# Latent attention with rotary keys, then int8 feed-forward and layer norms

A Trainium2 kernel in raw Bass, and a series of changes to it. Each change is traced through the code, then its result is given.

Sixteen heads times two query halves give 32 passes, run as 16 pairs. The Tensor engine writes score blocks into two PSUM slots (banks 0-3 and 4-5), and the Scalar engine takes their exponentials into a ring of 24 SBUF blocks. The Vector engine handles three key tiles per pass through bank 6 with a polynomial, and normalises the sums that gather in bank 7. The Pool engine adds biases (`add_ffn_bias` writes `Z` from `Y`), the Sync engine moves the heads, and a slower attention runs under `If(bad == 1)` when a range test fails. Projection, norm, rounding, feed-forward and a second norm follow (half 0's projection and norm run inside pairs 9 to 11), and explicit semaphore counts order all engines.

## The inputs

The reference program's inputs, by name, type and shape:

~~~text
L0_attn_x: float32 [1, 4096, 256]
L0_attn_Wd_q_w: float32 [256, 128]
L0_attn_Wd_q_b: float32 [128]
L0_attn_Wu_q_w: float32 [128, 256]
L0_attn_Wu_q_b: float32 [256]
L0_attn_Wq_r_w: float32 [128, 256]
L0_attn_Wq_r_b: float32 [256]
L0_attn_Wk_r_w: float32 [256, 256]
L0_attn_Wk_r_b: float32 [256]
L0_attn_Wd_kv_w: float32 [256, 128]
L0_attn_Wd_kv_b: float32 [128]
L0_attn_Wu_k_w: float32 [128, 256]
L0_attn_Wu_k_b: float32 [256]
L0_attn_Wu_v_w: float32 [128, 256]
L0_attn_Wu_v_b: float32 [256]
L0_attn_Wo_w: float32 [256, 256]
L0_attn_Wo_b: float32 [256]
L0_ffn_weight_int8: int8 [256, 256]
L0_ffn_weight_scale: float32 [256, 1]
L0_ffn_bias: float32 [256]
~~~

## The kernel

This version passes the check below. Parts that the changes do not touch are left out, as marked.

~~~python
import numpy as np
import concourse.bass as bass
from concourse import mybir
from contextlib import ExitStack
S = 4096
D = 256
DQ = 128
H = 16
HD = D // H
EPS = 1e-5
SCALE = 1.0 / float(np.sqrt(np.float32(H + DQ + DQ)))
CH = 512
NCH = S // CH
HALF = S // 2
TH = HALF // 128
NT = 2 * H
PAIRS = NT // 2
KT = S // 128
QB = HALF // CH
BATCHES1 = ((TH, 22), (22, 28), (28, KT))
BATCHES2 = ((0, 12), (12, 22), (22, KT))
UPPER = KT // 2
BY_VECTOR = (15, 30, 31)
ORDER = [(kt, j) for n in range(14) for j in range(QB) for kt in (n, UPPER + n)] + [(14, j) for j in range(QB)]
assert len(ORDER) == (KT - len(BY_VECTOR)) * QB
SLOT_BANKS = ((0, 4), (4, 2))
D_BANK, OT = 6, 7
UNIT_BLOCKS = sum(n for _, n in SLOT_BANKS)
UNITS = 4
RING = UNITS * UNIT_BLOCKS
def make_groups():
    groups = []
    for par in range(2):
        left = list(ORDER)
        while left:
            n = SLOT_BANKS[len(groups) % 2][1]
            groups.append((par, left[:n]))
            left = left[n:]
    return groups
GROUPS = make_groups()
NG = len(GROUPS)
CYCLES = 2 * len(BY_VECTOR)
STEPS_A_CYCLE = NG // CYCLES
assert NG % 2 == 0 and NG == CYCLES * STEPS_A_CYCLE
BLOCK_STEPS = (0, 3, 6, 9)
AHEAD = 2
def group_place(g):
    return g // 2 % UNITS * UNIT_BLOCKS + g % 2 * SLOT_BANKS[0][1]
PLACE = {(par, kt, j): group_place(g) + n for g, (par, blocks) in enumerate(GROUPS) for n, (kt, j) in enumerate(blocks)}
def make_values():
    ready = []
    for g, (par, blocks) in enumerate(GROUPS):
        ready += [(g, par, kt) for kt, j in blocks if [b for b in ORDER if b[0] == kt][-1] == (kt, j)]
    for c in range(CYCLES):
        ready.append((STEPS_A_CYCLE * c + 6, c // len(BY_VECTOR), BY_VECTOR[c % len(BY_VECTOR)]))
    at = [[] for _ in range(NG)]
    earliest = 3
    for par in range(2):
        step = earliest
        for g, _, kt in sorted(r for r in ready if r[1] == par):
            step = max(step, g)
            while step < NG - 1 and (step % 2 == 0 or len(at[step]) == 2):
                step += 1
            at[min(step, NG - 1)].append((par, kt))
        earliest = step + 2
    return at
VALUES = make_values()
VALUE_ORDER = [v for at in VALUES for v in at]
assert [par for par, _ in VALUE_ORDER] == [0] * KT + [1] * KT
def value_count(par, kt):
    return VALUE_ORDER.index((par, kt)) + 1
def group_needs(g):
    mine = {group_place(g) + n for n in range(len(GROUPS[g][1]))}
    need = None
    for back in range(1, 2 * NG):
        pair, other = divmod(g - back, NG)
        par, blocks = GROUPS[other]
        for n, (kt, _) in enumerate(blocks):
            if group_place(other) + n in mine:
                mine.discard(group_place(other) + n)
# ... lines 81 to 85 left out
HK = 3 * HD
PROJECT_PAIR = 9
STATS_PAIR = 10
NORM_PAIR = 11
KR = 6 * HD
KM = KR + 3
K_SCALE = 2.0 ** 6
Q_SCALE = float(np.float32(SCALE / np.log(2.0) * 2.0 ** 8))
UNIT = 2.0 ** 14
EXP_SCALE = float(np.float32(np.log(2.0) / UNIT))
SHIFT_K = -(2.0 ** 7)
LOWEST = -126.0 * UNIT
TO_BITS = 2.0 ** 23 / UNIT
LEAD = 0.013534166053898067
POLY = [float(np.float32(c / LEAD)) for c in
        (0.50996422, 0.31201605, 0.16661336, -0.0021252)]
V_SCALE = float(np.float32(LEAD / 2))
THETA = (np.float32(10000.0) ** (np.float32(-2.0) * np.arange(D // 2, dtype=np.float32))
         / np.float32(D // 2)).astype(np.float32)
TURNED = 32
assert not THETA[TURNED // 2:].any()
FRACTION = 0.55
SUM_LOW = 2.0 ** -88
SUM_HIGH = 2.0 ** 90
SHIFT_MOST = 126.0 / (1.0 - FRACTION) * FRACTION * UNIT / -SHIFT_K
SQUARE_MOST = 6.0e4 ** 2
MAGIC = 1.5 * 2.0 ** 23
W_DQ, W_DKV, W_KR, W_UK, W_QR, W_UQ, W_UV, W_O, W_END = np.cumsum(
    [0, 2 * DQ, 2 * DQ, 2 * D, D, D, D, D, 2 * D]).tolist()
B_DQ, B_DKV, B_KR, B_UK, B_QR, B_UQ, B_UV, B_END = 0, 1, 2, 4, 6, 8, 10, 12
def build(nc, xT_d, x_d, w_d, bias_d, rows_d, tab_d, sel_d, ident_d, w8_d, out_d,
# ... lines 117 to 121 left out
    ALU = mybir.AluOpType
    ACT = mybir.ActivationFunctionType
    AX = mybir.AxisListType.X
    ds = bass.ds
    ctx = ExitStack()
    with ctx:
        def sb(name, shape, dt):
            return ctx.enter_context(nc.sbuf_tensor(name, shape, dt))
        def sem(name):
            return ctx.enter_context(nc.semaphore(name))
        def dram(name, shape, dt):
            return nc.dram_tensor(name, shape, dt).ap()
# ... lines 134 to 203 left out
        C = {n: [cut((2 * m + p) * K1, (2, CH)) for p in range(2)] for m, n in enumerate("kq")}
        A = {n: [cut(4 * K1 + (2 * m + p) * CH, (CH,)) for p in range(2)] for m, n in enumerate("kq")}
        B = {n: [cut(6 * K1 + (2 * m + p) * CH, (CH,))[0:TURNED, :] for p in range(2)] for m, n in enumerate("kq")}
# ... lines 207 to 211 left out
        V = arena[:, 22 * K1:30 * K1].rearrange("p (h t r) -> p h t r", h=H, r=HD)
        P = arena[:, 0:RING * CH]
# ... lines 214 to 217 left out
        Y = cut(22 * K1, (KT, D))
# ... lines 219 to 221 left out
        Z = [ctkv[:, :].rearrange("p (t n) -> p t n", n=D), cut(4 * K1, (TH, D))]
# ... lines 223 to 228 left out
        def heads_out(half, k, at, n, rows=slice(0, 128)):
            if half == 0:
                return ctkv[rows, k * HALF + at:k * HALF + at + n]
            return (bits, mantissa)[k][rows, at:at + n]
        PS = ctx.enter_context(nc.psum_tensor("PS", [128, 8 * CH], fp32))
        def bank(b, n=1):
            return PS[:, b * CH:(b + n) * CH]
# ... lines 236 to 325 left out
        NSTEP = 7
        EV0, ST0, RP0 = 8, 16, 12
        GRP = 8
        STEPS = 8
        ROPE = 6
        E0 = EV0 + GRP * NCH
        VALUE_BANKS = [4, 5, 6, 7, 4, 5, 6, 7, 0, 1, 2, 3, 4, 5, 6, 7]
        PER_PAIR = CYCLES * QB
# ... lines 334 to 345 left out
        def load_shift(sp, s, t, par):
            for half in range(2):
                sp.dma_start(Qst[par][64 * half + HK:64 * half + HK + 1, :], m_rows[ds(t, 1), :]).then_inc(s, 16)
        STACK_INC = 10 * 16
        def load_values(sp, s, t, par):
            sp.dma_start(Vh[par][:, :, 0:HD],
                         v_dram[ds(t % H, 1), :, :].rearrange("a p (t r) -> (a p) t r", r=HD)).then_inc(s, 16)
        def load_thirds(sp, s, t):
            h = t % H
            def head_rows(src, at, first, n, copies):
                part = src[first:first + n, ds(at, 1), :, :].rearrange("a h r c -> (a h) r c")
                return part if n == copies else part.broadcast_to([copies, HD, part.shape[2]])
            first = 0
            for n in (3, 2, 1):
                sp.dma_start(K3[HD * first:HD * (first + n), :], head_rows(k3_rows, h, 0, n, n)).then_inc(s, 16)
                sp.dma_start(Q3[HD * first:HD * (first + n), :], head_rows(q3_rows, t, 3 - n, 1, n)).then_inc(s, 16)
                first += n
        def store_head(sp, a, t, count, par):
            sp.wait_ge(a.norm, NORM0 + NSTEP * count + 5)
            for j in range(QB):
                sp.dma_start(o_rows[ds(t, 1), :, j * CH:(j + 1) * CH].rearrange("a r c -> (a r) c"),
                             o_norm[par][32 * j:32 * j + HD, :]).then_inc(a.out[par], 16)
        def attention_sync(sp, a, first, end):
            with sp.Fori(first, end) as i:
                for par in range(2):
                    sp.wait_ge(a.qk, QK0 + NG * i + NG // 2 * (par + 1))
                    load_stack(sp, a.stack[par], 2 * i + 2 + par, par)
                    load_shift(sp, a.stack[par], 2 * i + 2 + par, par)
                    store_head(sp, a, 2 * i + par, 2 * i + par, par)
                    load_values(sp, a.vh[par], 2 * i + 2 + par, par)
        def load_heads(sp, a, half, parts):
            for par in range(2):
                sp.wait_ge(a.out[par], 1 + 16 * QB * (PAIRS // 2 if half == 0 else PAIRS - 1))
            for k, rows in parts:
                sp.dma_start(heads_out(half, k, 0, HALF, rows),
                             o_dram[half, k * 128 + rows.start:k * 128 + rows.stop, :]).then_inc(a.heads[half], 16)
        EVERY, MOST = slice(0, 128), slice(0, 128 - 2 * HD)
        def last_heads(sp, a):
            for par in range(2):
                first = 128 - (2 - par) * HD
                sp.wait_ge(a.norm, NORM0 + NSTEP * (NT - 2 + par) + 5)
                for j in range(QB):
                    sp.dma_start(heads_out(1, 1, j * CH, CH, slice(first, first + HD)),
                                 o_norm[par][32 * j:32 * j + HD, :]).then_inc(a.last, 16)
        def attention_tensor(pe, a):
            def score_block(out, par, kt, j):
                low = 64 * (kt // UPPER)
                at = kt % UPPER * 128
                return nc.tensor.matmul(out, Kst[par][low:low + HK + 1, at:at + 128],
                                        Qst[par][low:low + HK + 1, j * CH:(j + 1) * CH], start=True, stop=True)
            def scores(g):
                par, blocks = GROUPS[g]
                for k, (kt, j) in enumerate(blocks):
                    last = score_block(bank(SLOT_BANKS[g % 2][0] + k), par, kt, j)
                last.then_inc(a.qk, 1)
            def block(n, par, kt, j):
                pe.wait_ge(b_bits, n)
                score_block(bank(D_BANK), par, kt, j).then_inc(b_qk, 1)
            def cycle_block(i, c, j):
                after, of = divmod(c + AHEAD, CYCLES)
                par = of // len(BY_VECTOR)
                if of % len(BY_VECTOR) == 0 and j == 0:
                    pe.wait_ge(a.stack[par], STACK_INC * (i + after + 1))
                block(PER_PAIR * i + QB * (c + AHEAD) + j, par, BY_VECTOR[of % len(BY_VECTOR)], j)
            def values(i, par, kt):
                if VALUE_ORDER.index((par, kt)) == KT * par:
# ... lines 412 to 414 left out
                if vector:
                    c = BY_VECTOR.index(kt) + par * len(BY_VECTOR)
                    pe.wait_ge(b_exp, CYCLES * i + c + 1)
                first, last_kt = VALUE_ORDER[KT * par][1], VALUE_ORDER[KT * par + KT - 1][1]
# ... lines 419 to 424 left out
            def project_step(n):
                pe.wait_ge(b_bits, PER_PAIR * PROJECT_PAIR + QB * AHEAD + 3 * n + 1)
                for k in range(2):
                    last = project_tile(2 * n + k, PS[:, D_BANK * CH + k * D:D_BANK * CH + (k + 1) * D])
                last.then_inc(a.proj, 1)
            def pair(i, more=True, project=False):
                for s in range(NG):
                    c, at = divmod(s, STEPS_A_CYCLE)
                    pe.wait_ge(a.exp, NG * i + s + 1)
                    if s + 2 < NG:
                        scores(s + 2)
                    elif more:
                        scores(s + 2 - NG)
                    if at in BLOCK_STEPS and (more or c + AHEAD < CYCLES):
                        n = QB * c + BLOCK_STEPS.index(at)
                        if project and n and (n - 1) % 3 == 0:
                            pe.wait_ge(a.added, (n - 1) // 3 + 1)
                        cycle_block(i, c, BLOCK_STEPS.index(at))
                    if project and at - 1 in BLOCK_STEPS:
                        n = QB * c + BLOCK_STEPS.index(at - 1)
                        if n % 3 == 0:
                            if n == 0:
                                pe.wait_ge(a.heads[0], 16 * 2)
                                pe.wait_ge(a.yb, KT)
                            project_step(n // 3)
                    for par, kt in VALUES[s]:
                        values(i, par, kt)
            pe.wait_ge(a.stack[0], STACK_INC)
            scores(0)
            scores(1)
            for n in range(QB * AHEAD):
                kt, j = BY_VECTOR[n // QB], n % QB
                if n == 0:
                    score_block(bank(D_BANK), 0, kt, j).then_inc(b_qk, 1)
                else:
                    block(n, 0, kt, j)
            bias_out()
            with nc.Fori(0, PROJECT_PAIR, engines=(pe.engine,), hint_back_edge=True) as i:
                pair(i)
            pair(PROJECT_PAIR, project=True)
            with nc.Fori(PROJECT_PAIR + 1, PAIRS - 1, engines=(pe.engine,), hint_back_edge=True) as i:
                pair(i)
            pair(PAIRS - 1, more=False)
        def bias_out():
            for k in range(2):
                last = nc.tensor.matmul(PS[:, OT * CH:OT * CH + D], bv_wide[:, k, :],
                                        w[:, W_O + k * D:W_O + (k + 1) * D], start=k == 0, stop=k == 1)
            last.then_inc(s_bo, 1)
        def project_tile(t, out, cs=(0, 1), starts=True, stops=True):
            for c in cs:
                last = nc.tensor.matmul(out, heads_out(t // TH, c, t % TH * 128, 128),
                                        w[:, W_O + c * D:W_O + (c + 1) * D], start=c == 0 and starts, stop=c == 1 and stops)
            return last
        PROJECT = (5, 6, 7)
        def project_half(pe, a, half):
            pe.wait_ge(a.heads[half], 16 * 2)
            for g in range(TH // 2):
                n = TH // 2 * half + g
                if g >= len(PROJECT):
                    pe.wait_ge(a.added, n - len(PROJECT) + 1)
                for k in range(2):
                    at = PROJECT[g % len(PROJECT)] * CH + k * D
                    last = project_tile(2 * n + k, PS[:, at:at + D])
                last.then_inc(a.proj, 1)
            pe.wait_ge(a.added, TH // 2 * (half + 1))
        def serial_attention_tensor(pe, a):
            with pe.Fori(0, NT) as t:
                pe.wait_ge(a.stack[0], 7 * 16 * (t + 1))
                pe.wait_ge(a.vh[0], 16 * (t + 1))
                for kt in range(KT):
                    pe.wait_ge(a.exp, 1 + KT * t + kt)
                    for j in range(QB):
                        last = nc.tensor.matmul(bank(j), K3[0:KM, kt * 128:(kt + 1) * 128],
                                                Q3[0:KM, j * CH:(j + 1) * CH], start=True, stop=True)
                    last.then_inc(a.qk, 1)
                    pe.wait_ge(a.exp, 1 + KT * t + kt + 1)
# ... lines 501 to 504 left out
                                                Vh[0][:, kt, :], P3[:, j * CH:(j + 1) * CH],
                                                start=kt == 0, stop=kt == KT - 1)
                    last.then_inc(a.pv, 1)
        def serial_attention_scalar(act, a):
            with act.Fori(0, NT) as t:
                for kt in range(KT):
                    act.wait_ge(a.qk, QK0 + KT * t + kt + 1)
                    act.wait_ge(a.pv, PV0 + KT * t + kt)
                    nc.scalar.activation(P3, bank(0, QB), ACT.Exp, scale=EXP_SCALE,
                                         bias=small[:, 8 + (kt in BY_VECTOR):9 + (kt in BY_VECTOR)]).then_inc(a.exp, 1)
        def serial_attention_vector(dve, a):
            with dve.Fori(0, NT // 2) as i:
                for par in range(2):
                    norm(dve, a, 2 * i + par, i, par)
        def serial_attention_sync(sp, a):
            def one(t, par):
                sp.wait_ge(a.qk, QK0 + KT * t)
                load_thirds(sp, a.stack[0], t)
                sp.dma_start(Q3[KR:KM, :],
                             m3_rows[:, ds(t, 1), :].rearrange("a b c -> a (b c)")).then_inc(a.stack[0], 16)
                sp.wait_ge(a.pv, PV0 + KT * t)
                load_values(sp, a.vh[0], t, 0)
                store_head(sp, a, t, t, par)
            for t in range(NT // 2):
                one(t, t % 2)
            load_heads(sp, a, 0, ((0, EVERY), (1, EVERY)))
            for t in range(NT // 2, NT):
                one(t, t % 2)
            for par in range(2):
                sp.wait_ge(a.out[par], 1 + 16 * QB * PAIRS)
            for k in range(2):
                sp.dma_start(heads_out(1, k, 0, HALF), o_dram[1, k * 128:(k + 1) * 128, :]).then_inc(a.heads[1], 16)
        def add_tiles(dve, a, n, b):
            y2 = Y[:, 2 * n:2 * n + 2, :]
            dve.wait_ge(a.proj, n + 1)
            nc.vector.tensor_tensor(y2, bank(b).rearrange("p (a b) -> p a b", a=2), y2, ALU.add).then_inc(a.added, 1)
        def add_half(dve, a, half):
            for g in range(TH // 2):
                add_tiles(dve, a, TH // 2 * half + g, PROJECT[g % len(PROJECT)])
        def tile_stats(s, n):
            for t in (2 * n, 2 * n + 1):
                nc.vector.bn_stats(bn[:, t, :], Y[:, t, :]).then_inc(s, 1)
        def tile_moments(s, n):
            for t in (2 * n, 2 * n + 1):
                nc.vector.bn_aggr(mv[:, t, :], bn[:, t, :]).then_inc(s, 1)
        def stats(dve, a, tiles):
            for t in tiles:
                nc.vector.bn_stats(bn[:, t, :], Y[:, t, :]).then_inc(a.bn, 1)
            dve.wait_ge(a.bn, tiles[-1] + 1)
            for t in tiles:
                nc.vector.bn_aggr(mv[:, t, :], bn[:, t, :]).then_inc(a.mv, 1)
        def deviation(s, first, end):
            nc.scalar.activation(rstd[:, first:end], mv[:, first:end, 1], ACT.Sqrt, bias=small[:, 6:7]).then_inc(s, 1)
        def inverse(dve, s, count, first, end):
            nc.vector.reciprocal(rstd[:, first:end], rstd[:, first:end]).then_inc(s, 1)
            dve.wait_ge(s, count + 1)
            nc.vector.scalar_tensor_tensor(out=nmr[:, first:end], in0=mv[:, first:end, 0], scalar=-1.0,
                                           in1=rstd[:, first:end], op0=ALU.mult, op1=ALU.mult).then_inc(s, 1)
        def norm_by_vector(s, tiles):
            for t in tiles:
                nc.vector.tensor_scalar(Y[:, t, :], Y[:, t, :], rstd[:, t:t + 1], nmr[:, t:t + 1],
                                        ALU.mult, ALU.add).then_inc(s, 1)
        def norm_by_scalar(s, tiles):
            for t in tiles:
                nc.scalar.activation(Y[:, t, :], Y[:, t, :], ACT.Identity, bias=nmr[:, t:t + 1],
                                     scale=rstd[:, t:t + 1]).then_inc(s, 1)
        def largest(s, q):
            nc.vector.tensor_reduce(absmax[:, q:q + 1], Y[:, 8 * q:8 * q + 8, :].rearrange("p t n -> p (t n)"),
                                    AX, ALU.max, apply_absolute_value=True).then_inc(s, 1)
        def add_out_bias(s):
            for t in range(KT):
                nc.gpsimd.tensor_tensor(Y[:, t, :], Y[:, t, :], bo, ALU.add).then_inc(s, 1)
        def add_ffn_bias(s, half, first=0, end=TH):
            for t in range(first, end):
                nc.gpsimd.tensor_tensor(Z[half][:, t, :], Y[:, TH * half + t, :], fb, ALU.add).then_inc(s, 1)
        VECTOR_ROUNDS = 7
        def scale_and_round(engine, part, s, done):
            q = qf[:, part * 1024:(part + 1) * 1024]
            engine.tensor_scalar(q, Y[:, 4 * part:4 * part + 4, :].rearrange("p t n -> p (t n)"), xs[:, 1:2], -128.0,
                                 ALU.mult, ALU.max).then_inc(s, 1)
            engine.wait_ge(s, done + 1)
            engine.tensor_scalar(q, q, 127.0, MAGIC, ALU.min, ALU.add).then_inc(s, 1)
        def attention_scalar(act, a, first, end):
            with act.Fori(first, end) as i:
                waited = -2 * KT
                for g in range(NG):
                    need = group_needs(g)
                    act.wait_ge(a.qk, QK0 + NG * i + g + 1)
                    if need > waited:
                        act.wait_ge(a.pv, PV0 + 2 * KT * i + need)
                        waited = need
                    k, at = len(GROUPS[g][1]), group_place(g)
                    nc.scalar.activation(P[:, at * CH:(at + k) * CH], bank(SLOT_BANKS[g % 2][0], k),
                                         ACT.Exp, scale=EXP_SCALE).then_inc(a.exp, 1)
        def norm(dve, a, count, i, par):
            base = NORM0 + NSTEP * count
            dve.wait_ge(a.pv, PV0 + KT * count + KT)
            nc.vector.tensor_copy(o_raw, bank(OT)).then_inc(a.norm, 1)
            dve.wait_ge(a.norm, base + 1)
            nc.vector.transpose(turned, o_raw).then_inc(a.norm, 1)
            dve.wait_ge(a.norm, base + 2)
            sums = turned.rearrange("p (b r) -> p b r", r=32)[:, :, HD]
            nc.vector.reciprocal(sum_inv[:, :], sums).then_inc(a.norm, 1)
            dve.wait_ge(a.norm, base + 3)
            nc.vector.transpose(row_inv.rearrange("p (b r) -> p b r", r=32),
                                sum_inv[:, :].unsqueeze(2).to_broadcast([128, few, 32])).then_inc(a.norm, 1)
            dve.wait_ge(a.out[par], 1 + 16 * QB * i)
            dve.wait_ge(a.norm, base + 4)
            nc.vector.tensor_tensor(o_norm[par], o_raw, row_inv, ALU.mult).then_inc(a.norm, 1)
            nc.vector.scalar_tensor_tensor(out=sums_ok[:, :], in0=sums, scalar=sum_low,
                                           in1=sums_ok[:, :], op0=ALU.is_ge, op1=ALU.mult).then_inc(a.norm, 1)
            dve.wait_ge(a.norm, base + 6)
            nc.vector.scalar_tensor_tensor(out=sums_ok[:, :], in0=sums, scalar=SUM_HIGH,
                                           in1=sums_ok[:, :], op0=ALU.is_le, op1=ALU.mult).then_inc(a.norm, 1)
            dve.wait_ge(a.norm, base + 7)
        def block_bits(dve, n, j):
            dve.wait_ge(b_qk, n + 1)
            nc.vector.tensor_scalar(bits[:, j * CH:(j + 1) * CH].bitcast(int32), bank(D_BANK), LOWEST, TO_BITS,
                                    ALU.max, ALU.mult).then_inc(b_bits, 1)
# ... lines 624 to 630 left out
        def poly_step(dve, n, c, j, used=None):
# ... lines 632 to 638 left out
            else:
# ... lines 640 to 643 left out
                last.then_inc(b_exp if j == 3 else b_poly, 1)
        def attention_vector(dve, a, first, end, hooks={}, more=True):
            def pair(i, more=True, hooks={}):
                for c in range(CYCLES):
                    loads = more or c + AHEAD < CYCLES
                    works = more or c + AHEAD - 1 < CYCLES
                    n = CYCLES * i + c + AHEAD - 1
                    of = (c + AHEAD - 1) % CYCLES
                    before = (c + AHEAD - 3) % CYCLES
                    used = PV0 + 2 * KT * (i + (c + AHEAD - 3) // CYCLES) + value_count(
                        before // len(BY_VECTOR), BY_VECTOR[before % len(BY_VECTOR)])
                    for j in range(QB):
                        if loads:
                            if j == 0:
                                dve.wait_ge(b_split, 2 * (n + 1))
                            block_bits(dve, QB * (n + 1) + j, j)
                        if works:
                            poly_step(dve, n, of, j, used)
                        if QB * c + j in hooks:
                            hooks[QB * c + j]()
                    if loads:
                        split_bits(dve, n + 1)
                    if c == CYCLES // 2 - 1:
                        norm(dve, a, 2 * i, i, 0)
                norm(dve, a, 2 * i + 1, i, 1)
# ... lines 669 to 673 left out
        def vector_begins(dve):
            for n in range(AHEAD):
                if n:
                    dve.wait_ge(b_split, 2 * n)
                for j in range(QB):
                    block_bits(dve, QB * n + j, j)
                if n:
                    for j in range(QB):
                        poly_step(dve, n - 1, n - 1, j)
                split_bits(dve, n)
        block_ = ctx.enter_context(nc.Block())
        @block_.sync
        def _(sp):
            def load_x(c, par):
                sp.dma_start(xT[par], xT_d[:, ds(c * CH, CH)].rearrange("(k p) c -> p k c", k=2)).then_inc(s_x[par], 16)
            def load_tables(c, par):
                sp.dma_start(tab[par], tab_d[:, :, ds(c * CH, CH)]).then_inc(s_tab[par], 16)
# ... lines 691 to 702 left out
                def chunk_of(dst):
                    return dst.rearrange("(k p) c -> p k c", k=2)
                def q_chunk(src):
                    return src[ds(half, 1), :, ds((2 * ii + par) * CH, CH)].rearrange("a f c -> (a f) c")
# ... lines 707 to 716 left out
            def next_chunk(c, par):
                sp.wait_ge(s_mm, GRP * c + 5)
                load_x(c + 2, par)
                sp.wait_ge(s_rope, RP0 + ROPE * (c + 1))
                load_tables(c + 2, par)
# ... lines 722 to 734 left out
            for par in range(2):
                load_stack(sp, fast.stack[par], par, par)
            sp.wait_ge(s_shift, 1)
            for par in range(2):
                for half in range(2):
                    sp.dma_start(Qst[par][64 * half + HK:64 * half + HK + 1, :],
                                 shift[par:par + 1, 0:HALF]).then_inc(fast.stack[par], 16)
            for half in range(2):
                sp.wait_ge(s_shift, half + 1)
                sp.dma_start(m_dram[half, :, :], shift[:, half * HALF:(half + 1) * HALF]).then_inc(s_m, 16)
            sp.wait_ge(s_ev, E0 + KT // 2)
# ... lines 746 to 748 left out
            sp.wait_ge(s_v0, 2)
            sp.dma_start(Y, x_d.rearrange("(t p) n -> p t n", p=128)).then_inc(fast.y, 16)
            attention_sync(sp, fast, 0, PAIRS // 2)
            load_heads(sp, fast, 0, ((0, EVERY), (1, EVERY)))
            attention_sync(sp, fast, PAIRS // 2, PAIRS - 1)
            sp.wait_ge(b_exp, CYCLES * PAIRS)
            load_heads(sp, fast, 1, ((0, EVERY), (1, MOST)))
            last_heads(sp, fast)
# ... lines 757 to 759 left out
            with sp.If(bad == 1):
# ... lines 761 to 774 left out
                                    dst = k3_dram[part, :, ds(c * CH, CH)]
                                else:
                                    dst = q3_dram[part, half, :, cc * CH:(cc + 1) * CH]
                                sp.dma_start(dst.rearrange("(k p) c -> p k c", k=2), thirds[part]).then_inc(t_out, 16)
                sp.wait_ge(t_out, 1 + 48 * 2 * NCH)
                with sp.Fori(0, NT) as t:
                    sp.wait_ge(g_out, 1 + 16 * t)
                    load_thirds(sp, g_in, t)
                    sp.wait_ge(g_m, 1 + 4 * t + 4)
                    sp.dma_start(m3_rows[:, ds(t, 1), :].rearrange("a b (q j) -> (b q) a j", j=128),
                                 gpart[:, :, :]).then_inc(g_out, 16)
                sp.wait_ge(g_out, 1 + 16 * NT)
                sp.wait_ge(t_rows, 1)
                sp.wait_ge(e_fin, 12)
                sp.wait_ge(e_zv, 4)
                sp.wait_ge(fast.zb, TH)
                sp.dma_start(Y, x_d.rearrange("(t p) n -> p t n", p=128)).then_inc(full.y, 16)
                serial_attention_sync(sp, full)
                sp.wait_ge(full.heads[1], 16 * 2)
            def store(ready, count, first, end):
                sp.wait_ge(ready, count)
                sp.dma_start(out_d[first * 128:end * 128, :].rearrange("(t p) n -> p t n", p=128),
                             Y[:, first:end, :]).then_inc(e_out, 16)
            for first, end in ((0, 4), (4, 8), (8, 12), (12, 17)):
                store(e_fa, end, first, end)
            store(e_fv, 4, 22, 26)
            store(e_fa, 22, 17, 22)
            store(e_fv, 8, 26, KT - 2)
            store(e_fa, 24, KT - 2, KT)
            sp.wait_ge(e_out, 16 * 8)
        @block_.tensor
        def _(pe):
            pe.wait_ge(s_w, 48)
            def project(e, out_bank, lhsT, rhs):
                for k, (l, r) in enumerate(zip(lhsT, rhs)):
                    last = nc.tensor.matmul(bank(out_bank), l, r, start=k == 0, stop=k == len(lhsT) - 1)
                last.then_inc(s_mm, 1)
            with pe.Fori(0, NCH // 2) as i:
                for par in range(2):
                    c = 2 * i + par
# ... lines 815 to 817 left out
                    def wcut(at, k=0, width=0, lo=0):
                        return w[:, at + k * width + lo:at + k * width + lo + 128]
                    def group(e, lhsT, rhs):
                        pe.wait_ge(s_ev, EV0 + GRP * (c - 1) + e + 1)
                        project(e, e, lhsT, rhs)
# ... lines 823 to 833 left out
            def make_values(first, end, evacuated):
                for n in range(first, end):
                    pe.wait_ge(s_ev, E0 + evacuated[n - first])
                    for k in range(2):
                        kt = 2 * n + k
                        at = VALUE_BANKS[n] * CH + k * D
                        last = nc.tensor.matmul(PS[:, at:at + D], ctkv[:, kt * 128:(kt + 1) * 128],
                                                w[:, W_UV:W_UV + D], start=True, stop=True)
                    last.then_inc(s_mm, 1)
            def lengths(n, half, first_bank):
                for c in range(NCH // 2):
                    for k in range(2):
                        at = half * HALF + c * CH
                        last = nc.tensor.matmul(PS[0:H, (first_bank + c) * CH:(first_bank + c + 1) * CH], sel[:, k, :],
                                                sq[n][:, k, at:at + CH], start=k == 0, stop=k == 1)
                last.then_inc(s_len, 1)
            DONE = ST0 + STEPS * NCH
            pe.wait_ge(s_const, 1)
# ... lines 852 to 863 left out
            lengths("q", 1, 0)
            pe.wait_ge(s_shift, 1)
            pe.wait_ge(s_range, 1)
            make_values(12, 16, (12, 12, 12, 12))
            pe.wait_ge(s_shift, 2)
            pe.wait_ge(s_range, 2)
            pe.wait_ge(s_ev, E0 + 16)
# ... lines 871 to 873 left out
            attention_tensor(pe, fast)
            pe.wait_ge(fast.exp, NG * PAIRS)
            pe.wait_ge(fast.heads[1], 16 * 2)
            for t in range(TH, KT):
                if t == KT - 2:
                    pe.wait_ge(fast.norm, NORM0 + NSTEP * (NT - 1) + 1)
                if t % 2 == 0:
                    nc.tensor.matmul(bank(t % TH // 2), identb[0:1, :], zero_row[:, :], start=True, stop=False)
# ... lines 882 to 888 left out
            pe.wait_ge(s_bad, 2)
            nc.tensor.matmul(PS[0:1, 0:1], small[:, 1:2], ones[:, 0:1], start=True, stop=True).then_inc(s_count, 1)
            pe.wait_ge(s_flag, 1)
            bad = pe.value_load(flag[0:1, 0:1], min_val=0, max_val=1)
            with pe.If(bad == 1):
                with pe.Fori(0, NT) as t:
# ... lines 895 to 903 left out
                    nc.tensor.transpose(PS[0:H, 0:128], gmax[:, :], ident[:, :]).then_inc(g_tr, 1)
                pe.wait_ge(g_m, 1 + 4 * NT)
                pe.wait_ge(fast.added, KT // 2)
                pe.wait_ge(t_rows, 1)
                serial_attention_tensor(pe, full)
                pe.wait_ge(full.yb, KT)
                pe.wait_ge(full.norm, NORM0 + NSTEP * (NT - 1) + 1)
                project_half(pe, full, 0)
                project_half(pe, full, 1)
# ... lines 913 to 915 left out
            pe.wait_ge(e_sc, 3)
            nc.tensor.matmul(PS[:, CH:CH + 2], ones[0:1, :], small[0:1, 4:6], start=True, stop=True).then_inc(e_t2, 1)
            def transposes(n):
                pe.wait_ge(e_qi, n + 1)
# ... lines 920 to 947 left out
        def _(act):
# ... lines 949 to 987 left out
            def shifts(half, first_bank):
                act.wait_ge(s_len, 3 + half)
                act.wait_ge(s_dve, ST0 + STEPS * NCH + 4)
                nc.scalar.activation(shift[:, half * HALF:(half + 1) * HALF],
                                     PS[0:H, first_bank * CH:first_bank * CH + HALF], ACT.Sqrt,
                                     scale=kmax[:, 3:4]).then_inc(s_shift, 1)
            values_out(0, 8)
            nc.scalar.activation(xs[:, 0:1], small[:, 6:7], ACT.Sqrt)
# ... lines 996 to 1051 left out
        def _(pool):
# ... lines 1053 to 1057 left out
            for p in range(2):
                for kt in BY_VECTOR:
                    nc.gpsimd.memset(Vh[p][:, kt, HD:2 * HD], V_SCALE).then_inc(s_ones, 1)
            pool.wait_ge(s_ones, 2 + 2 * len(BY_VECTOR))
            with pool.Fori(0, NCH // 2) as i:
                for par in range(2):
# ... lines 1064 to 1099 left out
        def _(dve):
# ... lines 1101 to 1133 left out
            nc.vector.tensor_copy(sel[:, :, :], sel32[:, :, :]).then_inc(s_const, 1)
            with dve.Fori(0, NCH // 2) as i:
                for par in range(2):
                    c = 2 * i + par
# ... lines 1138 to 1148 left out
                        nc.vector.tensor_copy(hi[m], x[m]).then_inc(s_dve, 1)
                    for m, n in enumerate("kq"):
                        dve.wait_ge(s_dve, base + 3 + m)
                        nc.vector.tensor_tensor(sq[n][:, :, cols], hi[m], hi[m], ALU.mult).then_inc(s_dve, 1)
                    for m in range(2):
                        nc.vector.tensor_tensor(lo[m], x[m], hi[m], ALU.subtract).then_inc(s_dve, 1)
            base = ST0 + STEPS * NCH
            for half in range(2):
                dve.wait_ge(s_len, half + 1)
                nc.vector.reduce_max(kmax[:, half:half + 1], PS[0:H, half * HALF:(half + 1) * HALF], AX).then_inc(s_dve, 1)
            dve.wait_ge(s_dve, base + 2)
            nc.vector.tensor_tensor(kmax[:, 2:3], kmax[:, 0:1], kmax[:, 1:2], ALU.max).then_inc(s_dve, 1)
            dve.wait_ge(s_dve, base + 3)
            nc.vector.tensor_scalar(kmax[:, 3:4], kmax[:, 2:3], FRACTION ** 2 / SHIFT_K ** 2, None, ALU.mult).then_inc(s_dve, 1)
            for half, first in ((0, 4), (1, 0)):
                dve.wait_ge(s_shift, half + 1)
                nc.vector.reduce_max(kmax[:, 4 + half:5 + half], PS[0:H, first * CH:first * CH + HALF], AX).then_inc(s_range, 1)
            nc.vector.memset(sums_ok[:, :], 1.0).then_inc(s_sums, 1)
            vector_begins(dve)
            dve.wait_ge(s_bo, 1)
            nc.vector.tensor_tensor(bo, PS[:, OT * CH:OT * CH + D], bo, ALU.add).then_inc(s_bo2, 1)
            def check_range():
                dve.wait_ge(s_range, 2)
                for n in range(3):
                    nc.vector.tensor_scalar(range_ok[:, n:n + 1], kmax[:, (2, 4, 5)[n]:(2, 4, 5)[n] + 1],
                                            SQUARE_MOST, None, ALU.is_le).then_inc(s_range, 1)
                dve.wait_ge(s_range, 5)
                nc.vector.tensor_tensor(kmax[:, 4:5], kmax[:, 4:5], kmax[:, 5:6], ALU.max).then_inc(s_range, 1)
                dve.wait_ge(s_range, 6)
                nc.vector.tensor_tensor(kmax[:, 4:5], kmax[:, 4:5], kmax[:, 3:4], ALU.mult).then_inc(s_range, 1)
                dve.wait_ge(s_range, 7)
# ... lines 1180 to 1200 left out
            def first_norms(n):
# ... lines 1202 to 1207 left out
                else:
                    dve.wait_ge(fast.z, TH)
                    largest(fast.am, n - 8)
            attention_vector(dve, fast, 0, PROJECT_PAIR)
            adds = {3 * n: lambda n=n: add_tiles(dve, fast, n, D_BANK) for n in range(8)}
            attention_vector(dve, fast, PROJECT_PAIR, STATS_PAIR, {**adds, 22: check_range, 23: ffn_weights})
            dve.wait_ge(fast.added, TH // 2)
            attention_vector(dve, fast, STATS_PAIR, NORM_PAIR, {n: lambda n=n: first_stats(n) for n in range(9)})
            attention_vector(dve, fast, NORM_PAIR, NORM_PAIR + 1, {2 * n + 2: lambda n=n: first_norms(n) for n in range(10)})
            attention_vector(dve, fast, NORM_PAIR + 1, PAIRS - 1)
            attention_vector(dve, fast, PAIRS - 1, PAIRS, more=False)
            nc.vector.tensor_reduce(small[:, 0:1], sums_ok[:, :], AX, ALU.min).then_inc(s_bad, 1)
            dve.wait_ge(s_bad, 1)
# ... lines 1221 to 1243 left out
            with dve.If(bad == 1):
                with dve.Fori(0, 2) as half:
                    for n in range(NCH):
# ... lines 1247 to 1257 left out
                        nc.vector.tensor_copy(thirds[2], rest).then_inc(t_step, 1)
                with dve.Fori(0, NT) as t:
                    for qt in range(HALF // 128):
                        dve.wait_ge(g_s, HALF // 128 * t + qt + 1)
# ... lines 1262 to 1284 left out
                for q in range(2):
                    largest(full.am, q)
                dve.wait_ge(full.zb, TH)
            dve.wait_ge(fast.am, 2)
            dve.wait_ge(e_fin, 8)
# ... lines 1290 to 1295 left out
            dve.wait_ge(e_t1, 1)
            nc.vector.reduce_max(small[0:1, 3:4], PS[0:1, 0:128], AX).then_inc(e_sc, 1)
            dve.wait_ge(e_sc, 1)
            nc.vector.tensor_scalar(small[0:1, 4:5], small[0:1, 3:4], 1.0 / 127.0, EPS,
                                    ALU.mult, ALU.max).then_inc(e_sc, 1)
            dve.wait_ge(e_sc, 2)
            nc.vector.reciprocal(small[0:1, 5:6], small[0:1, 4:5]).then_inc(e_sc, 1)
            dve.wait_ge(e_t2, 1)
            nc.vector.tensor_copy(xs[:, :], PS[:, CH:CH + 2]).then_inc(e_sc, 1)
            dve.wait_ge(e_sc, 4)
            for n in range(VECTOR_ROUNDS):
                scale_and_round(nc.vector, n, e_qf, 2 * n)
            for g in range(KT // 2 + 2):
                if g < KT // 2:
                    dve.wait_ge(e_ff, g + 1)
                    if g % (TH // 2) == 0:
                        dve.wait_ge((fast.zb, e_zb)[g // (TH // 2)], TH)
                    first = 2 * g
                    nc.vector.scalar_tensor_tensor(out=Y[:, first:first + 2, :],
                                                   in0=bank(4 + g % 4).rearrange("p (a b) -> p a b", a=2),
                                                   scalar=xs[:, 0:1], in1=Z[first // TH][:, first % TH:first % TH + 2, :],
                                                   op0=ALU.mult, op1=ALU.add).then_inc(e_y2, 1)
                if 1 <= g <= KT // 2:
                    dve.wait_ge(e_y2, g)
                    tile_stats(e_bn2, g - 1)
                if g >= 2:
                    dve.wait_ge(e_bn2, 2 * g - 2)
                    tile_moments(e_mv2, g - 2)
                for b, (first, end) in enumerate(BATCHES2):
                    if 2 * g == end + 4:
                        dve.wait_ge(e_sd2, b + 1)
                        inverse(dve, e_rs2, 2 * b, first, end)
# ... lines 1328 to 1331 left out
_A = "L0_attn_"
_F = "L0_ffn_"
def kernel(**inputs):
    import concourse.bacc as bacc
    from concourse.bass_utils import run_bass_kernel_spmd
    def get(name):
        return np.asarray(inputs[name])
    def fold(m):
        return m.reshape(-1, 128, m.shape[1]).transpose(1, 0, 2).reshape(128, -1)
    def columns(b):
        return b.reshape(-1, 128).T
    x = get(_A + "x").reshape(S, D)
    angle = (np.arange(S, dtype=np.float32)[None, :] * np.repeat(THETA[:TURNED // 2], 2)[:, None]).astype(np.float32)
    sign = np.tile(np.float32([-1, 1]), TURNED // 2)[:, None]
# ... lines 1346 to 1365 left out
    for name, a in arrays.items():
        given[name + "_dram"] = a = np.ascontiguousarray(a)
        args.append(nc.dram_tensor(name + "_dram", a.shape, mybir.dt.from_np(a.dtype), kind="ExternalInput").ap())
    args.append(nc.dram_tensor("out", (S, D), mybir.dt.float32, kind="ExternalOutput").ap())
# ... lines 1370 to 1373 left out
~~~

## The check

Each version is built for the chip and then run in the instruction-level simulator with its race detector on. The run must end, and the outputs must be finite and agree with the reference within bounds. A version can fail by a data race (a PSUM bank conflict among them), a semaphore race, a deadlock, NaN or inf, wrong values, a read of memory that it has not written, or a refusal by the build. The simulator fills memory that was never written with NaN and refuses most reads of bytes that still belong to an earlier tile.

## Change 1, to the kernel above

This one passes the check and is taken as given; some later changes start from it.

~~~diff
--- before.py
+++ after.py
@@ -59,9 +59,8 @@
         step = earliest
         for g, _, kt in sorted(r for r in ready if r[1] == par):
             step = max(step, g)
-            while step < NG - 1 and (step % 2 == 0 or len(at[step]) == 2):
-                step += 1
             at[min(step, NG - 1)].append((par, kt))
+            step += 1
         earliest = step + 2
     return at
 VALUES = make_values()
@@ -459,10 +458,10 @@
                 else:
                     block(n, 0, kt, j)
             bias_out()
-            with nc.Fori(0, PROJECT_PAIR, engines=(pe.engine,), hint_back_edge=True) as i:
+            with pe.Fori(0, PROJECT_PAIR) as i:
                 pair(i)
             pair(PROJECT_PAIR, project=True)
-            with nc.Fori(PROJECT_PAIR + 1, PAIRS - 1, engines=(pe.engine,), hint_back_edge=True) as i:
+            with pe.Fori(PROJECT_PAIR + 1, PAIRS - 1) as i:
                 pair(i)
             pair(PAIRS - 1, more=False)
         def bias_out():
@@ -787,8 +786,8 @@
                 sp.wait_ge(t_rows, 1)
                 sp.wait_ge(e_fin, 12)
                 sp.wait_ge(e_zv, 4)
+                sp.dma_start(Y, x_d.rearrange("(t p) n -> p t n", p=128)).then_inc(full.y, 16)
                 sp.wait_ge(fast.zb, TH)
-                sp.dma_start(Y, x_d.rearrange("(t p) n -> p t n", p=128)).then_inc(full.y, 16)
                 serial_attention_sync(sp, full)
                 sp.wait_ge(full.heads[1], 16 * 2)
             def store(ready, count, first, end):
~~~

## Change 2, on top of change 1

~~~diff
--- before.py
+++ after.py
@@ -1160,7 +1160,7 @@
             dve.wait_ge(s_dve, base + 3)
             nc.vector.tensor_scalar(kmax[:, 3:4], kmax[:, 2:3], FRACTION ** 2 / SHIFT_K ** 2, None, ALU.mult).then_inc(s_dve, 1)
             for half, first in ((0, 4), (1, 0)):
-                dve.wait_ge(s_shift, half + 1)
+                dve.wait_ge(s_len, 3 + half)
                 nc.vector.reduce_max(kmax[:, 4 + half:5 + half], PS[0:H, first * CH:first * CH + HALF], AX).then_inc(s_range, 1)
             nc.vector.memset(sums_ok[:, :], 1.0).then_inc(s_sums, 1)
             vector_begins(dve)
@@ -1307,8 +1307,8 @@
             for g in range(KT // 2 + 2):
                 if g < KT // 2:
                     dve.wait_ge(e_ff, g + 1)
-                    if g % (TH // 2) == 0:
-                        dve.wait_ge((fast.zb, e_zb)[g // (TH // 2)], TH)
+                    if g == TH // 2:
+                        dve.wait_ge(e_zb, TH)
                     first = 2 * g
                     nc.vector.scalar_tensor_tensor(out=Y[:, first:first + 2, :],
                                                    in0=bank(4 + g % 4).rearrange("p (a b) -> p a b", a=2),
~~~

The change makes the Vector engine's range reduce_max calls wait on s_len instead of s_shift, and removes the final loop's wait on fast.zb at g equal to 0. Two things are to be checked: whether each reduce_max is ordered against the shifts activation on the same PSUM banks, and whether add_ffn_bias's writes of Z[0] are ordered before the final scalar_tensor_tensor reads them.

`shifts` on the Scalar engine waits for `s_len` at 3 + half and for `s_dve` at `ST0 + STEPS * NCH + 4`, which is 16 + 64 + 4 = 84. It then reads `PS[0:H, ...]` over HALF columns, four banks. On the Vector engine the two key maxima, the `tensor_tensor` and the `tensor_scalar` into `kmax[:, 3:4]` raise `s_dve` from 80 to 84. The next Vector instruction is the half-0 `reduce_max` over banks 4 to 7, partitions 0 to 15, now held only by `s_len` 3.

The increment that releases the activation therefore precedes the reduce, and the reduce counts on `s_range`, which `shifts` does not await. Two engines read bank 4 in one quadrant with no order. The Trainium skill's PSUM page counts reads against reads as a collision that raises an error and returns wrong data.

In the final loop, of the waits on the writers of `Z`, only `e_zb` at g = 8 remains, so the reads of `Z[0]` at g = 0 to 7 lose `fast.zb`. That is a second fault, met later because the loop follows all 16 attention pairs.

Verdict: it fails with a data race.

Result: the version failed with a data race.

~~~text
PsumBankConflict: PSUM bank conflict (core 0): Activation READ(PS) and the earlier DVE READ(PS) both use PSUM bank 4, partitions 0-31, and nothing orders them: the earlier instruction is DVE instruction #83 and engine Activation is only synchronized with DVE instructions through #82. Two engines may not access one 2048-byte PSUM bank within the same 32-partition quadrant at the same time, reads included and whether or not their bytes overlap (here partitions 0-15 on DVE and 0-15 on Activation): the bank is one single-ported RAM per partition and the hardware does not arbitrate. On trn2 the NEFF runs to completion and NRT reports TRAINIUM_NC_ERROR_TYPE_PSUM_COLLISION (NRT_EXEC_COMPLETED_WITH_ERR, code 1004), a colliding read can return corrupted data and a colliding Activation or DVE write is mostly dropped; measured for every pairing of a PE write, an Activation read or write and a DVE read or write in one block, clean across quadrants and across banks. Order the two with a semaphore wait, or put them on different banks. (neuron-cc's scheduler fences such pairs, in a pass concourse does not run; Tile serializes the accesses to each PSUM bank.)
[cut]
~~~

## Change 3, on top of change 1

~~~diff
--- before.py
+++ after.py
@@ -786,8 +786,8 @@
                 sp.wait_ge(t_rows, 1)
                 sp.wait_ge(e_fin, 12)
                 sp.wait_ge(e_zv, 4)
+                sp.wait_ge(fast.zb, TH)
                 sp.dma_start(Y, x_d.rearrange("(t p) n -> p t n", p=128)).then_inc(full.y, 16)
-                sp.wait_ge(fast.zb, TH)
                 serial_attention_sync(sp, full)
                 sp.wait_ge(full.heads[1], 16 * 2)
             def store(ready, count, first, end):
@@ -1307,8 +1307,8 @@
             for g in range(KT // 2 + 2):
                 if g < KT // 2:
                     dve.wait_ge(e_ff, g + 1)
-                    if g % (TH // 2) == 0:
-                        dve.wait_ge((fast.zb, e_zb)[g // (TH // 2)], TH)
+                    if g == TH // 2:
+                        dve.wait_ge(e_zb, TH)
                     first = 2 * g
                     nc.vector.scalar_tensor_tensor(out=Y[:, first:first + 2, :],
                                                    in0=bank(4 + g % 4).rearrange("p (a b) -> p a b", a=2),
~~~

The change puts the wait on fast.zb back in front of the fallback reload of Y, and removes the Vector engine's wait on fast.zb at g equal to 0 in the final loop. Two things are to be checked: whether the fallback reload of Y follows every earlier access to Y, and whether the remaining waits order add_ffn_bias's writes of Z[0] before scalar_tensor_tensor reads them on both paths.

`add_ffn_bias` reads `Y[:, TH * half + t, :]` and increments once per tile, 16 times for half 0. `sp.wait_ge(fast.zb, TH)` now stands ahead of the reload's `dma_start`, so those 16 Pool reads are complete before `Y` is overwritten. The reload is not where this version breaks.

The same 16 Pool instructions write `Z[0]`, which is `ctkv`. At g = 0 the Vector engine waits for `e_ff` 1 and reads `Z[0][:, 0:2, :]`. `e_ff` counts the products in `bank(4 + g % 4)`; their inputs were rounded from `Y` by `scale_and_round`, which does not touch `Z`. The `e_zb` wait comes at g = 8, after eight reads of `Z[0]`, and counts the other half.

With `bad == 1` the Vector engine passes `dve.wait_ge(full.zb, TH)`. With `bad == 0` that branch and the Sync engine's `fast.zb` wait are both skipped. The architecture page of the Trainium skill says engines synchronise only through semaphores, so the g = 0 read of `ctkv` races with Pool's write of it.

Verdict: it fails with a data race.

Result: the version failed with a data race.

~~~text
RaceCondition: Single-core race (core 0)
READ(ctkv) without proper synchronization with prior op WRITE(ctkv) which is Pool instruction #100, but this READ is only synchronized with Pool instructions through #99.
Prior Instruction I-6985 :  PL TensorTensor wait:S[a_tiles_normed]>=16 out=[dt.float32@ctkv_set:[[4096, 128], [1, 256]]] in=[dt.float32@arena_set+22528:[[30720, 128], [1, 256]], dt.float32@rows_set+256:[[1024, 128], [1, 256]]] op=AluOpType.add  update:S[a_normed_plus_bias]++1
[cut]
~~~

## Change 4, on top of change 1

~~~diff
--- before.py
+++ after.py
@@ -59,8 +59,9 @@
         step = earliest
         for g, _, kt in sorted(r for r in ready if r[1] == par):
             step = max(step, g)
+            while step < NG - 1 and (step % 2 == 0 or len(at[step]) == 2):
+                step += 1
             at[min(step, NG - 1)].append((par, kt))
-            step += 1
         earliest = step + 2
     return at
 VALUES = make_values()
@@ -786,8 +787,8 @@
                 sp.wait_ge(t_rows, 1)
                 sp.wait_ge(e_fin, 12)
                 sp.wait_ge(e_zv, 4)
+                sp.wait_ge(fast.zb, TH)
                 sp.dma_start(Y, x_d.rearrange("(t p) n -> p t n", p=128)).then_inc(full.y, 16)
-                sp.wait_ge(fast.zb, TH)
                 serial_attention_sync(sp, full)
                 sp.wait_ge(full.heads[1], 16 * 2)
             def store(ready, count, first, end):
~~~

The change restores the odd-step and two-per-step limits in make_values, and puts the wait on fast.zb back in front of the fallback reload of Y. Two things are to be checked: whether the resulting VALUES order lets every a.pv wait from group_needs be met without a cycle through a.qk and a.exp, and whether the reload of Y follows add_ffn_bias's last read of Y.

`NG` is 78, and `group_place` gives a place out again eight groups later within a pair. Step s of the Tensor engine waits for `a.exp` s + 1, then issues `scores(s + 2)` and the values of step s. Group g's exponential can thus rely on any value at step g - 1 or earlier. The limits put par 0 on odd steps 3 to 39 and par 1 on 41 to 77. The widest gap from a key tile's first group to its value is five, group 18 to step 23 and group 44 to step 49, where seven would do. Across pairs every value lies at or before step 77, ahead of the next pair's group 0. The Vector tiles sit at steps 7, 21, 33, 47, 59 and 73, after the score blocks that the making of cycle c's tile takes, the last of them at step 13c - 4. No wait closes a circle.

`add_ffn_bias` increments `fast.zb` with each of its 16 instructions that read `Y` for half 0. `sp.wait_ge(fast.zb, TH)` precedes the `dma_start`, so the last of those reads is complete. Those adds use fast-path tiles whose norms the Vector engine awaits with `fast.z` in pair 11, so the wait needs nothing from `full.y`, and `serial_attention_sync` still follows both lines.

Verdict: it passes the check.

Result: the version passed the check.

## Change 5, to the kernel above

~~~diff
--- before.py
+++ after.py
@@ -59,9 +59,8 @@
         step = earliest
         for g, _, kt in sorted(r for r in ready if r[1] == par):
             step = max(step, g)
-            while step < NG - 1 and (step % 2 == 0 or len(at[step]) == 2):
-                step += 1
             at[min(step, NG - 1)].append((par, kt))
+            step += 1
         earliest = step + 2
     return at
 VALUES = make_values()
@@ -1308,8 +1307,8 @@
             for g in range(KT // 2 + 2):
                 if g < KT // 2:
                     dve.wait_ge(e_ff, g + 1)
-                    if g % (TH // 2) == 0:
-                        dve.wait_ge((fast.zb, e_zb)[g // (TH // 2)], TH)
+                    if g == TH // 2:
+                        dve.wait_ge(e_zb, TH)
                     first = 2 * g
                     nc.vector.scalar_tensor_tensor(out=Y[:, first:first + 2, :],
                                                    in0=bank(4 + g % 4).rearrange("p (a b) -> p a b", a=2),
~~~

The change makes make_values advance one step after each value, without the odd-step and two-per-step limits, and removes the final Vector loop's wait on fast.zb at g equal to 0. Two things are to be checked: whether the new VALUES order leaves every wait on a.pv, a.exp and b_exp satisfiable, and whether add_ffn_bias's writes of Z[0] are ordered before scalar_tensor_tensor reads them.

Within a pair `group_place` hands out a place again after eight groups, so a block's value must come within seven steps of its group. Without the limits par 0 takes steps 3 to 38 and par 1 steps 41 to 77. The widest gap from a key tile's first group to its value is four, for instance group 2 to step 6 and group 44 to step 48. Vector tiles sit at steps 7, 20, 33, 46, 59 and 72; the Vector iteration that makes cycle c's tile takes score blocks up to step 13c - 4, which are earlier. The waits on `a.pv`, `a.exp` and `b_exp` can all be met.

`Z[0]` is `ctkv`. Pool's `add_ffn_bias` writes it in 16 instructions counted by `fast.zb`. At g = 0 the Vector engine now waits only for `e_ff` 1, a count of products made from rounded `Y`, and reads `Z[0][:, 0:2, :]`. The `e_zb` wait arrives at g = 8 and counts the other half. The Sync engine's `fast.zb` wait lies under `sp.If(bad == 1)`, as does the Vector engine's `full.zb` wait under its own `If`. With `bad == 0` nothing orders Pool's write of `ctkv` before this read.

Verdict: it fails with a data race.

Result: the version failed with a data race.

~~~text
RaceCondition: Single-core race (core 0)
READ(ctkv) without proper synchronization with prior op WRITE(ctkv) which is Pool instruction #100, but this READ is only synchronized with Pool instructions through #99.
Prior Instruction I-6987 :  PL TensorTensor wait:S[a_tiles_normed]>=16 out=[dt.float32@ctkv_set:[[4096, 128], [1, 256]]] in=[dt.float32@arena_set+22528:[[30720, 128], [1, 256]], dt.float32@rows_set+256:[[1024, 128], [1, 256]]] op=AluOpType.add  update:S[a_normed_plus_bias]++1
[cut]
~~~

## Change 6, on top of change 1

~~~diff
--- before.py
+++ after.py
@@ -516,7 +516,7 @@
                 for par in range(2):
                     norm(dve, a, 2 * i + par, i, par)
         def serial_attention_sync(sp, a):
-            def one(t, par):
+            def one(t, i, par):
                 sp.wait_ge(a.qk, QK0 + KT * t)
                 load_thirds(sp, a.stack[0], t)
                 sp.dma_start(Q3[KR:KM, :],
@@ -524,11 +524,13 @@
                 sp.wait_ge(a.pv, PV0 + KT * t)
                 load_values(sp, a.vh[0], t, 0)
                 store_head(sp, a, t, t, par)
-            for t in range(NT // 2):
-                one(t, t % 2)
+            with sp.Fori(0, PAIRS // 2) as i:
+                for par in range(2):
+                    one(2 * i + par, i, par)
             load_heads(sp, a, 0, ((0, EVERY), (1, EVERY)))
-            for t in range(NT // 2, NT):
-                one(t, t % 2)
+            with sp.Fori(PAIRS // 2, PAIRS) as i:
+                for par in range(2):
+                    one(2 * i + par, i, par)
             for par in range(2):
                 sp.wait_ge(a.out[par], 1 + 16 * QB * PAIRS)
             for k in range(2):
@@ -1307,8 +1309,8 @@
             for g in range(KT // 2 + 2):
                 if g < KT // 2:
                     dve.wait_ge(e_ff, g + 1)
-                    if g % (TH // 2) == 0:
-                        dve.wait_ge((fast.zb, e_zb)[g // (TH // 2)], TH)
+                    if g == TH // 2:
+                        dve.wait_ge(e_zb, TH)
                     first = 2 * g
                     nc.vector.scalar_tensor_tensor(out=Y[:, first:first + 2, :],
                                                    in0=bank(4 + g % 4).rearrange("p (a b) -> p a b", a=2),
~~~

The change turns the two unrolled Python loops of serial_attention_sync into sp.Fori loops over pairs, and removes the final Vector loop's wait on fast.zb at g equal to 0. Two things are to be checked: whether the wait values and ds offsets in one equal the unrolled ones for every head, and whether add_ffn_bias's writes of Z[0] are ordered before scalar_tensor_tensor reads them.

`PAIRS // 2` is 8, so the first `sp.Fori` gives t = 2i + par from 0 to 15 and the second, i from 8 to 15, gives 16 to 31. These are the unrolled ranges, with par equal to t % 2. `one` uses t in `QK0 + KT * t`, `PV0 + KT * t`, `ds(t, 1)` and the count of `store_head`; `attention_sync` already passes loop expressions to `load_values` and `store_head`, and another `sp.Fori` passes one to `load_thirds`. par stays a Python number, so `o_norm[par]` and `a.out[par]` are the same. The loops keep every wait and offset.

Pool's `add_ffn_bias` writes `Z[0]`, which is `ctkv`, and counts 16 on `fast.zb`. The final Vector loop at g = 0 waits for `e_ff` 1, the product in `bank(4)`, then reads `Z[0][:, 0:2, :]` as `in1`. That product comes from rounded `Y` and says nothing about `Z`. `e_zb` is awaited at g = 8, for `Z[1]`.

The Vector engine's `full.zb` wait lies under `dve.If(bad == 1)`. When `bad` is 0 it is skipped, and the read of `ctkv` has no order after Pool's write.

Verdict: it fails with a data race.

Result: the version failed with a data race.

~~~text
RaceCondition: Single-core race (core 0)
READ(ctkv) without proper synchronization with prior op WRITE(ctkv) which is Pool instruction #100, but this READ is only synchronized with Pool instructions through #99.
Prior Instruction I-6775 :  PL TensorTensor wait:S[a_tiles_normed]>=16 out=[dt.float32@ctkv_set:[[4096, 128], [1, 256]]] in=[dt.float32@arena_set+22528:[[30720, 128], [1, 256]], dt.float32@rows_set+256:[[1024, 128], [1, 256]]] op=AluOpType.add  update:S[a_normed_plus_bias]++1
[cut]
~~~
